# Earlier start for the first tile (first-layer result handed over in two halves), reordered second-round loads, and a re-sequenced vector-engine tail

A Trainium2 kernel in raw Bass, reviewed for correctness before it was run.

## The reference

~~~python
import numpy as np
import jax
import jax.numpy as jnp
def _softmax(x, axis=-1):
    return jax.nn.softmax(x, axis=axis)
def _gelu(x):
    return jax.nn.gelu(x, approximate=True)
def _silu(x):
    return jax.nn.silu(x)
def _sigmoid(x):
    return jax.nn.sigmoid(x)
def _layernorm(x, axis=-1, eps=1e-05):
    m = jnp.mean(x, axis=axis, keepdims=True)
    v = jnp.var(x, axis=axis, keepdims=True)
    return (x - m) / jnp.sqrt(v + eps)
def _scatter_add(tgt, idx, src, axis=0):
    return tgt.at[idx].add(src)
def _segment_sum(src, seg, n):
    return jax.ops.segment_sum(src, seg, n)
kernel_name = 'mk_cond_resid_d2_seqx_r4_1a746b'
def setup_inputs(seed: int=0):
    np.random.seed(seed)
    _w = jnp.asarray
    def _rec_inputs():
        import jax
        import jax.numpy as jnp
        _rk = jax.random.key(seed)
        x = -7.109e-05 + 0.9999 * jax.random.normal(jax.random.fold_in(_rk, 1), (32, 64, 512), jnp.float32)
        _lenS = 64 - jax.random.randint(jax.random.fold_in(_rk, 7), (32,), 0, max(1, 64 // 4) + 1, jnp.int32)
        _lenS2 = 64 - jax.random.randint(jax.random.fold_in(_rk, 8), (32,), 0, max(1, 64 // 4) + 1, jnp.int32)
        itok_B_1_198 = jax.random.randint(jax.random.fold_in(_rk, 11), (32,), 1, 199, jnp.int32)
        itok_B_0_6 = jax.random.randint(jax.random.fold_in(_rk, 12), (32,), 0, 7, jnp.int32)
        return (x, itok_B_1_198, itok_B_0_6)
    x, itok_B_1_198, itok_B_0_6 = _rec_inputs()
    def _L0_cond_setup():
        import jax, jax.numpy as jnp
        import numpy as np
        B, C, T = (128, 64, 512)
        S, D = (200, 64)
        key = jax.random.key(seed)
        k1, k2, k3 = jax.random.split(key, 3)
        x = jax.random.normal(k1, (B, C, T), dtype=jnp.float32)
        conditions = jax.random.randint(k2, (B,), 0, S, dtype=jnp.int64)
        weights = jax.random.normal(k3, (S, C, D), dtype=jnp.float32) / jnp.sqrt(jnp.float32(C))
        return {'x': x, 'conditions': conditions, 'weights': weights}
    _L0_cond_all = _L0_cond_setup()
    _L0_cond_in = {k: v for k, v in _L0_cond_all.items() if k in ('weights',)}
    del _L0_cond_all
    def _L1_cond_setup():
        import jax, jax.numpy as jnp
        import numpy as np
        B, T, D_IN, D_OUT = (16, 512, 512, 512)
        N_ADAPTERS, RANK = (8, 16)
        key = jax.random.key(seed)
        k_x, k_w, k_a, k_b, k_s, k_idx = jax.random.split(key, 6)
        x = jax.random.normal(k_x, (B, T, D_IN), dtype=jnp.float32)
        W = jax.random.normal(k_w, (D_OUT, D_IN), dtype=jnp.float32) * (1.0 / np.sqrt(D_IN))
        A = jax.random.normal(k_a, (N_ADAPTERS, RANK, D_IN), dtype=jnp.float32) * 0.02
        Bm = jax.random.normal(k_b, (N_ADAPTERS, D_OUT, RANK), dtype=jnp.float32) * 0.02
        scalings = jnp.ones((N_ADAPTERS,), dtype=jnp.float32)
        adapter_idx = jax.random.randint(k_idx, (B,), 0, N_ADAPTERS, dtype=jnp.int32)
        return {'x': x, 'W': W, 'A': A, 'Bm': Bm, 'scalings': scalings, 'adapter_idx': adapter_idx}
    _L1_cond_all = _L1_cond_setup()
    _L1_cond_in = {k: v for k, v in _L1_cond_all.items() if k in ('W', 'A', 'Bm', 'scalings')}
    del _L1_cond_all
    return {'x': x, 'itok_B_1_198': itok_B_1_198, 'itok_B_0_6': itok_B_0_6, 'L0_cond_weights': _L0_cond_in['weights'], 'L1_cond_W': _L1_cond_in['W'], 'L1_cond_A': _L1_cond_in['A'], 'L1_cond_Bm': _L1_cond_in['Bm'], 'L1_cond_scalings': _L1_cond_in['scalings']}
def reference(x, itok_B_1_198, itok_B_0_6, L0_cond_weights, L1_cond_W, L1_cond_A, L1_cond_Bm, L1_cond_scalings):
    import jax
    import jax.numpy as jnp
    def _L0_cond_ref(x, conditions, weights):
        import jax, jax.numpy as jnp
        import numpy as np
        B, C, T = (128, 64, 512)
        S, D = (200, 64)
        w = weights[conditions]
        return jnp.einsum('bct,bcd->bdt', x, w)
    def _L1_cond_ref(x, W, A, Bm, scalings, adapter_idx):
        import jax, jax.numpy as jnp
        import numpy as np
        B, T, D_IN, D_OUT = (16, 512, 512, 512)
        N_ADAPTERS, RANK = (8, 16)
        H = jnp.einsum('btd,od->bto', x, W)
        A_b = A[adapter_idx]
        B_b = Bm[adapter_idx]
        s_b = scalings[adapter_idx]
        xa = jnp.einsum('btd,brd->btr', x, A_b)
        delta = jnp.einsum('btr,bor->bto', xa, B_b)
        delta = jax.lax.stop_gradient(delta * s_b[:, None, None])
        return H + delta
    x = x + _L0_cond_ref(x, itok_B_1_198, L0_cond_weights)
    x = x + _L1_cond_ref(x, L1_cond_W, L1_cond_A, L1_cond_Bm, L1_cond_scalings, itok_B_0_6)
    return x
_drawn_inputs = setup_inputs
def setup_inputs(seed=0):
    import zlib
    import numpy as np
    out = dict(_drawn_inputs(seed))
    spreads = {'L1_cond_scalings': (1.0, 0.2)}
    factors = {}
    for name, (base, spread) in spreads.items():
        noise = np.random.default_rng([zlib.crc32(name.encode()), seed]).standard_normal(out[name].shape)
        drawn = base * np.exp(spread * noise) if base else spread * noise
        out[name] = jnp.asarray(drawn.astype(out[name].dtype))
    for name, factor in factors.items():
        out[name] = (out[name] * factor).astype(out[name].dtype)
    return out
~~~

## The kernel before

This version passed the check below.

~~~python
from contextlib import ExitStack
import concourse.bass as bass
from concourse import mybir
def adapted_residual_kernel(nc, x, indices, w0, w_t, a_t, b_t, scalings, b_parts, out):
    fp32 = mybir.dt.float32
    fp32r = mybir.dt.float32r
    int32 = mybir.dt.int32
    ALU = mybir.AluOpType
    ACT = mybir.ActivationFunctionType
    ds = bass.ds
    SAMPLES, C, T = x.shape
    P = 128
    PER = P // C
    TILES = SAMPLES // PER
    PAIRS = TILES // 2
    K = T // P
    ADAPTERS, RANK, OUT = b_t.shape
    AC = PER * RANK
    ROW = AC + OUT + AC
    HALF = (OUT + AC) // 2
    GROUPS = 4
    BANK = 512
    TURN = 6
    WARM_UP = 18
    FIRST = (AC, 0)
    OUT0 = (HALF, HALF - AC)
    SKIP0 = (0, AC)
    LOW_RANK_AT = ((1, HALF - AC), (0, 0))
    ctx = ExitStack()
    with ctx:
        def sb(name, shape, dt):
            return ctx.enter_context(nc.sbuf_tensor(name, shape, dt))
        def ps(name, shape):
            return ctx.enter_context(nc.psum_tensor(name, shape, fp32))
        def sem(name):
            return ctx.enter_context(nc.semaphore(name))
        index_sb = sb("index_sb", [1, 2, SAMPLES], int32)
        x_sb = sb("x_sb", [P, 2, T], fp32)
        w0_sb = sb("w0_sb", [P, 2, P], fp32)
        ident = sb("ident", [P, P], fp32)
        w_raw = sb("w_raw", [P, K, OUT], fp32)
        moving = sb("moving", [P, 2, K, ROW], fp32r)
        a_raw = sb("a_raw", [P, ADAPTERS, K * RANK], fp32)
        a_table = sb("a_table", [P, ADAPTERS, 2, K * RANK], fp32r)
        scale_sb = sb("scale_sb", [P, 1], fp32)
        b_raw = sb("b_raw", [P, OUT], fp32)
        b_split = sb("b_split", [P, 2, OUT], fp32r)
        b_table = sb("b_table", [C, ADAPTERS, OUT], fp32)
        b_stack = sb("b_stack", [P, 2, OUT], fp32r)
        y_high = sb("y_high", [P, 2, K * P], fp32r)
        y_low = sb("y_low", [P, 2, K * P], fp32r)
        warm = sb("warm", [1, 2], fp32)
        mask = sb("mask", [P, AC], fp32)
        low_rank = sb("low_rank", [P, AC], fp32)
        low_rank_split = sb("low_rank_split", [P, P], fp32r)
        low_rank_t = sb("low_rank_t", [P, 2, P], fp32r)
        out_sb = sb("out_sb", [P, TILES, OUT], fp32)
        y_ps = [ps(f"y_ps{i}", [P, K * P]) for i in range(2)]
        acc_ps = [[ps(f"acc_ps{i}_{j}", [P, BANK]) for j in range(2)] for i in range(2)]
        turn_ps = ps("turn_ps", [P, P])
        warm_ps = ps("warm_ps", [P, P])
        index_loaded = sem("index_loaded")
        tile_loaded = [sem("even_tile_loaded"), sem("odd_tile_loaded")]
        w_loaded = [sem(f"w_loaded{i}") for i in range(2)]
        a_loaded = sem("a_loaded")
        b_loaded = sem("b_loaded")
        w0_cleared = sem("w0_cleared")
        ident_step = sem("ident_step")
        ident_ready = sem("ident_ready")
        warm_ready = sem("warm_ready")
        mask_ready = sem("mask_ready")
        split_cleared = sem("split_cleared")
        w_diag = sem("w_diag")
        w_high_ready = sem("w_high_ready")
        w_low_ready = sem("w_low_ready")
        a_high_ready = sem("a_high_ready")
        a_ready = sem("a_ready")
        b_high_ready = sem("b_high_ready")
        b_low_ready = sem("b_low_ready")
        b_part_stored = [sem("b_high_stored"), sem("b_low_stored")]
        b_table_loaded = [sem("b_table_loaded"), sem("b_table_twins_loaded")]
        w0_ready = sem("w0_ready")
        a_cols_ready = sem("a_cols_ready")
        b_stack_ready = sem("b_stack_ready")
        b_twins_ready = sem("b_twins_ready")
        last_bank0_done = sem("last_bank0_done")
        y_done = sem("y_done")
        y_high_ready = sem("y_high_ready")
        y_low_ready = sem("y_low_ready")
        main_done = sem("main_done")
        low_rank_done = sem("low_rank_done")
        masked = sem("masked")
        split_high = sem("split_high")
        split_ready = sem("split_ready")
        turned = sem("turned")
        low_rank_ready = sem("low_rank_ready")
        acc_done = sem("acc_done")
        out0_ready = sem("out0_ready")
        out1_ready = sem("out1_ready")
        stored = sem("stored")
        LOADED = 16 * (1 + PER)
        block = ctx.enter_context(nc.Block())
        def read_indices(eng, kind, t, count):
            _, values = nc.values_load_multi_w_load_instructions(
                index_sb[0:1, kind, ds(PER * t, PER)], engines=(eng.engine,), min_val=0, max_val=count - 1)
            return values
        @block.sync
        def _(sync):
            sync.dma_start(index_sb[:], indices.rearrange("(a i) n -> a i n", a=1)).then_inc(index_loaded, 16)
            def load_x(t, odd):
                sync.dma_start(x_sb[:, odd, :], x[ds(PER * t, PER), :, :].rearrange("s c l -> (s c) l"),
                               ).then_inc(tile_loaded[odd], 16)
            def w0_of(t):
                return read_indices(sync, 0, t, w0.shape[0])
            def load_w0(which, odd):
                for s in range(PER):
                    sync.dma_start(w0_sb[s * C:(s + 1) * C, odd, s * C:(s + 1) * C],
                                   w0[ds(which[s], 1), :, :].rearrange("a c d -> (a c) d"),
                                   ).then_inc(tile_loaded[odd], 16)
            load_x(0, 0)
            sync.wait_ge(index_loaded, 16)
            sync.wait_ge(w0_cleared, 1)
            load_w0(w0_of(0), 0)
            load_x(1, 1)
            load_w0(w0_of(1), 1)
            sync.dma_start(b_raw[:], b_t.rearrange("a r n -> (a r) n")).then_inc(b_loaded, 16)
            sync.dma_start(scale_sb[:], scalings.rearrange("(a n) -> a n", n=1).to_broadcast([ADAPTERS, RANK]),
                           ).then_inc(b_loaded, 16)
            second = [w0_of(2), w0_of(3)]
            for odd in range(2):
                sync.wait_ge(y_done, 1 + odd)
                load_w0(second[odd], odd)
                load_x(2 + odd, odd)
            for twins in range(2):
                for part in range(2):
                    sync.wait_ge(b_part_stored[part], 16)
                    g = 2 * twins + part
                    sync.dma_start(b_table[g * RANK:(g + 1) * RANK, :, :], b_parts[part].rearrange("a r n -> r a n"),
                                   ).then_inc(b_table_loaded[twins], 16)
            with sync.Fori(2, PAIRS) as n:
                for odd in range(2):
                    sync.wait_ge(y_done, 2 * n + odd - 1)
                    load_x(2 * n + odd, odd)
                    load_w0(w0_of(2 * n + odd), odd)
            last, odd = TILES - 1, 1
            sync.wait_ge(out1_ready, TILES)
            sync.dma_start(out[PER * last:, :, OUT0[odd]:].rearrange("s c l -> (s c) l"),
                           out_sb[:, last, OUT0[odd]:]).then_inc(stored, 16)
        @block.gpsimd
        def _(pool):
            nc.gpsimd.memset(ident[:], 0.0).then_inc(ident_step, 1)
            nc.gpsimd.memset(w0_sb[:], 0.0).then_inc(w0_cleared, 1)
            pool.wait_ge(ident_step, 1)
            nc.gpsimd.affine_select(out=ident[:], in_=ident[:], compare_op=ALU.not_equal, fill=1.0,
                                    base=0, pattern=[[-1, P]], channel_multiplier=1).then_inc(ident_ready, 1)
            pool.wait_ge(ident_ready, 1)
            def add_identity(turn, odd):
                pool.wait_ge(tile_loaded[odd], LOADED * (turn + 1))
                nc.gpsimd.tensor_tensor(out=w0_sb[:, odd, :], in0=w0_sb[:, odd, :], in1=ident[:],
                                        op=ALU.add).then_inc(w0_ready, 1)
            def adapters_of(t):
                return read_indices(pool, 1, t, ADAPTERS)
            def take_a(which, t, odd, first=False):
                at = 0 if odd else AC + OUT
                if not first:
                    pool.wait_ge(main_done, t - 1)
                for s in range(PER):
                    dst = moving[:, :, :, at + s * RANK:at + (s + 1) * RANK].rearrange("p h k r -> p (h k) r")
                    src = a_table[:, ds(which[s], 1), :, :].rearrange("p a h (k r) -> p (a h k) r", k=K)
                    nc.gpsimd.tensor_copy(dst, src.bitcast(fp32)).then_inc(a_cols_ready, 1)
            pool.wait_ge(index_loaded, 16)
            first = [adapters_of(0), adapters_of(1)]
            add_identity(0, 0)
            pool.wait_ge(a_ready, 1)
            take_a(first[0], 0, 0, first=True)
            add_identity(0, 1)
            take_a(first[1], 1, 1, first=True)
            with pool.Fori(1, PAIRS) as n:
                add_identity(n, 0)
                take_a(adapters_of(2 * n), 2 * n, 0)
                add_identity(n, 1)
                take_a(adapters_of(2 * n + 1), 2 * n + 1, 1)
        @block.scalar
        def _(act):
            def load_w(j):
                act.dma_start(w_raw[:, 2 * j:2 * j + 2, :],
                              w_t[2 * j * P:2 * (j + 1) * P, :].rearrange("(k p) n -> p k n", p=P),
                              ).then_inc(w_loaded[j], 16)
            load_w(0)
            act.dma_start(a_raw[:], a_t).then_inc(a_loaded, 16)
            load_w(1)
            act.wait_ge(warm_ready, 1)
            nc.scalar.activation(warm[0:1, 1:2], warm[0:1, 0:1], ACT.Copy)
            def high_of_y(t, odd):
                act.wait_ge(y_done, t + 1)
                nc.scalar.activation(y_high[:, odd, :], y_ps[odd][:], ACT.Copy).then_inc(y_high_ready, 1)
            def copy_bank0(t, odd):
                act.wait_ge(acc_done, t + 1)
                nc.scalar.activation(
                    out_sb[:, ds(t, 1), 0:OUT0[odd]].rearrange("p a n -> p (a n)"),
                    acc_ps[odd][0][:, SKIP0[odd]:SKIP0[odd] + OUT0[odd]], ACT.Copy).then_inc(out0_ready, 1)
            def store(t):
                act.wait_ge(out1_ready, t + 1)
                act.wait_ge(out0_ready, t + 1)
                act.dma_start(out[ds(PER * t, PER), :, :].rearrange("(a s) c l -> (s c) a l", a=1),
                              out_sb[:, ds(t, 1), :]).then_inc(stored, 16)
            for k in range(K):
                act.wait_ge(w_diag, k + 1)
                nc.scalar.activation(moving[:, 0, k, AC:AC + OUT], w_raw[:, k, :], ACT.Copy).then_inc(w_high_ready, 1)
            high_of_y(0, 0)
            def store_b(part):
                act.dma_start(b_parts[part].rearrange("a r n -> (a r) n"),
                              b_split[:, part, :].bitcast(fp32)).then_inc(b_part_stored[part], 16)
            act.wait_ge(b_loaded, 16 * 2)
            nc.scalar.activation(b_split[:, 0, :], b_raw[:], ACT.Copy, scale=scale_sb[:, 0:1]).then_inc(b_high_ready, 1)
            act.wait_ge(b_high_ready, 1)
            store_b(0)
            act.wait_ge(b_low_ready, 1)
            store_b(1)
            high_of_y(1, 1)
            first = [read_indices(act, 1, t, ADAPTERS) for t in range(2)]
            high_of_y(2, 0)
            act.wait_ge(b_table_loaded[0], 16 * 2)
            for t in range(2):
                for s in range(PER):
                    nc.scalar.activation(b_stack[s * C + C // 2:(s + 1) * C, t, :],
                                         b_table[0:C // 2, ds(first[t][s], 1), :].rearrange("p a n -> p (a n)"),
                                         ACT.Copy).then_inc(b_twins_ready, 1)
            copy_bank0(0, 0)
            high_of_y(3, 1)
            copy_bank0(1, 1)
            with act.Fori(1, PAIRS - 1) as n:
                high_of_y(2 * n + 2, 0)
                store(2 * n - 2)
                copy_bank0(2 * n, 0)
                high_of_y(2 * n + 3, 1)
                store(2 * n - 1)
                copy_bank0(2 * n + 1, 1)
            store(TILES - 4)
            store(TILES - 3)
            copy_bank0(TILES - 2, 0)
            store(TILES - 2)
            last, odd = TILES - 1, 1
            act.wait_ge(last_bank0_done, 1)
            nc.scalar.activation(out_sb[:, last, 0:OUT0[odd]],
                                 acc_ps[odd][0][:, SKIP0[odd]:SKIP0[odd] + OUT0[odd]],
                                 ACT.Copy).then_inc(out0_ready, 1)
            act.wait_ge(out0_ready, TILES)
            act.dma_start(out[PER * last:, :, 0:OUT0[odd]].rearrange("s c l -> (s c) l"),
                          out_sb[:, last, 0:OUT0[odd]]).then_inc(stored, 16)
            act.wait_ge(stored, 16 * (TILES + 1))
        @block.vector
        def _(dve):
            nc.vector.memset(warm[:], 0.0).then_inc(warm_ready, 1)
            nc.vector.memset(mask[:], 0.0).then_inc(mask_ready, 1)
            nc.vector.memset(low_rank_split[:].bitcast(fp32), 0.0).then_inc(split_cleared, 1)
            dve.wait_ge(mask_ready, 1)
            for s in range(PER):
                nc.vector.memset(mask[s * C:(s + 1) * C, s * RANK:(s + 1) * RANK], 1.0).then_inc(mask_ready, 1)
            def low_of_y(t, odd):
                dve.wait_ge(y_high_ready, t + 1)
                nc.vector.tensor_tensor(out=y_low[:, odd, :], in0=y_ps[odd][:],
                                        in1=y_high[:, odd, :].bitcast(fp32),
                                        op=ALU.subtract).then_inc(y_low_ready, 1)
            def low_rank_part(t, odd):
                bank, at = LOW_RANK_AT[odd]
                dve.wait_ge(low_rank_done, t + 1)
                nc.vector.tensor_tensor(out=low_rank[:], in0=acc_ps[odd][bank][:, at:at + AC], in1=mask[:],
                                        op=ALU.mult).then_inc(masked, 1)
                parts = low_rank_split[:].rearrange("p (s h b r) -> p h s b r", s=PER, b=2, h=2)
                whole = low_rank[:].rearrange("p (s b r) -> p s b r", s=PER, b=1).to_broadcast([P, PER, 2, RANK])
                dve.wait_ge(masked, t + 1)
                nc.vector.tensor_copy(parts[:, 0], whole).then_inc(split_high, 1)
                dve.wait_ge(split_high, t + 1)
                nc.vector.tensor_tensor(out=parts[:, 1], in0=whole, in1=parts[:, 0].bitcast(fp32),
                                        op=ALU.subtract).then_inc(split_ready, 1)
            def take_turned(t, odd):
                dve.wait_ge(turned, t + 1)
                nc.vector.tensor_copy(low_rank_t[:, odd, :], turn_ps[:]).then_inc(low_rank_ready, 1)
            def copy_bank1(t, odd):
                dve.wait_ge(acc_done, t + 1)
                nc.vector.tensor_copy(out_sb[:, ds(t, 1), OUT0[odd]:OUT].rearrange("p a n -> p (a n)"),
                                      acc_ps[odd][1][:, 0:OUT - OUT0[odd]]).then_inc(out1_ready, 1)
            def adapters_of(t):
                return read_indices(dve, 1, t, ADAPTERS)
            def take_b(which, odd, rows=C):
                for s in range(PER):
                    nc.vector.tensor_copy(b_stack[s * C:s * C + rows, odd, :],
                                          b_table[0:rows, ds(which[s], 1), :].rearrange("p a n -> p (a n)"),
                                          ).then_inc(b_stack_ready, 1)
            def low_of_w(k):
                dve.wait_ge(w_high_ready, k + 1)
                nc.vector.tensor_tensor(out=moving[:, 1, k, AC:AC + OUT], in0=w_raw[:, k, :],
                                        in1=moving[:, 0, k, AC:AC + OUT].bitcast(fp32),
                                        op=ALU.subtract).then_inc(w_low_ready, 1)
            def add_diagonal(j):
                dve.wait_ge(w_loaded[j], 16)
                for k in (2 * j, 2 * j + 1):
                    diag = w_raw[:, k, k * P:(k + 1) * P]
                    nc.vector.tensor_tensor(out=diag, in0=diag, in1=ident[:], op=ALU.add).then_inc(w_diag, 1)
            dve.wait_ge(ident_ready, 1)
            dve.wait_ge(index_loaded, 16)
            first = [adapters_of(0), adapters_of(1)]
            add_diagonal(0)
            low_of_w(0)
            dve.wait_ge(a_loaded, 16)
            nc.vector.tensor_copy(a_table[:, :, 0, :], a_raw[:]).then_inc(a_high_ready, 1)
            dve.wait_ge(a_high_ready, 1)
            nc.vector.tensor_tensor(out=a_table[:, :, 1, :], in0=a_raw[:],
                                    in1=a_table[:, :, 0, :].bitcast(fp32),
                                    op=ALU.subtract).then_inc(a_ready, 1)
            add_diagonal(1)
            for k in range(1, K):
                low_of_w(k)
            low_of_y(0, 0)
            dve.wait_ge(b_high_ready, 1)
            nc.vector.scalar_tensor_tensor(out=b_split[:, 1, :], in0=b_raw[:], scalar=scale_sb[:, 0:1],
                                           in1=b_split[:, 0, :].bitcast(fp32),
                                           op0=ALU.mult, op1=ALU.subtract).then_inc(b_low_ready, 1)
            dve.wait_ge(mask_ready, 1 + PER)
            dve.wait_ge(split_cleared, 1)
            low_rank_part(0, 0)
            low_of_y(1, 1)
            first.append(adapters_of(2))
            take_turned(0, 0)
            low_of_y(2, 0)
            low_rank_part(1, 1)
            dve.wait_ge(b_table_loaded[0], 16 * 2)
            take_b(first[0], 0, C // 2)
            take_b(first[1], 1, C // 2)
            take_turned(1, 1)
            copy_bank1(0, 0)
            dve.wait_ge(b_table_loaded[1], 16 * 2)
            take_b(first[2], 0)
            first.append(adapters_of(3))
            low_of_y(3, 1)
            copy_bank1(1, 1)
            take_b(first[3], 1)
            def tile(t, odd):
                low_rank_part(t, odd)
                take_turned(t, odd)
                which = adapters_of(t + 2)
                copy_bank1(t, odd)
                low_of_y(t + 2, odd)
                take_b(which, odd)
            with dve.Fori(1, PAIRS - 1) as n:
                tile(2 * n, 0)
                tile(2 * n + 1, 1)
            for t in (TILES - 2, TILES - 1):
                low_rank_part(t, t % 2)
                take_turned(t, t % 2)
                copy_bank1(t, t % 2)
        @block.tensor
        def _(pe):
            def layer0(t, odd):
                pe.wait_ge(w0_ready, t + 1)
                for k in range(K):
                    last = nc.tensor.matmul(y_ps[odd][:, k * P:(k + 1) * P],
                                            x_sb[:, odd, k * P:(k + 1) * P], w0_sb[:, odd, :],
                                            start=True, stop=True)
                last.then_inc(y_done, 1)
            def main_bank(t, odd, bank, started, before_last_pass=None):
                at = FIRST[odd] + bank * HALF
                for n, (y, part) in enumerate(((y_high, 0), (y_high, 1), (y_low, 0))):
                    if not started and n == 1:
                        pe.wait_ge(w_low_ready, K)
                    if n == 2:
                        pe.wait_ge(y_low_ready, t + 1)
                        if before_last_pass:
                            before_last_pass()
                    for k in range(K):
                        ins = nc.tensor.matmul(acc_ps[odd][bank][:, 0:HALF], y[:, odd, k * P:(k + 1) * P],
                                               moving[:, part, k, at:at + HALF],
                                               start=(n == 0 and k == 0), stop=(n == 2 and k == K - 1))
                return ins
            def delta(t, odd, last=False):
                pe.wait_ge(low_rank_ready, t + 1)
                pe.wait_ge(b_stack_ready, PER * (t + 1))
                bank0 = nc.tensor.matmul(acc_ps[odd][0][:, SKIP0[odd]:SKIP0[odd] + OUT0[odd]],
                                         low_rank_t[:, odd, :], b_stack[:, odd, 0:OUT0[odd]],
                                         start=False, stop=True, skip_group_check=True)
                if last:
                    bank0.then_inc(last_bank0_done, 1)
                nc.tensor.matmul(acc_ps[odd][1][:, 0:OUT - OUT0[odd]], low_rank_t[:, odd, :],
                                 b_stack[:, odd, OUT0[odd]:OUT], start=False, stop=True,
                                 skip_group_check=True).then_inc(acc_done, 1)
            def layer1(t, odd, started=True, between=None, before_last_pass=None):
                pe.wait_ge(y_high_ready, t + 1)
                pe.wait_ge(a_cols_ready, PER * (t + 1))
                if started:
                    pe.wait_ge(out0_ready, t - 1)
                    pe.wait_ge(out1_ready, t - 1)
                else:
                    pe.wait_ge(w_high_ready, K)
                with_a = LOW_RANK_AT[odd][0]
                main_bank(t, odd, with_a, started).then_inc(low_rank_done, 1)
                if between:
                    between()
                main_bank(t, odd, 1 - with_a, True, before_last_pass).then_inc(main_done, 1)
            def turn(t):
                pe.wait_ge(split_ready, t + 1)
                nc.tensor.transpose(turn_ps[:], low_rank_split[:].bitcast(fp32), ident[:]).then_inc(turned, 1)
            def tile(t, odd):
                layer1(t, odd)
                turn(t)
                layer0(t + 2, odd)
                delta(t, odd)
            pe.wait_ge(ident_ready, 1)
            for _ in range(WARM_UP):
                nc.tensor.matmul(warm_ps[:], ident[:], ident[:], start=True, stop=True)
            layer0(0, 0)
            layer1(0, 0, started=False, between=lambda: layer0(1, 1))
            turn(0)
            layer0(2, 0)
            layer1(1, 1, started=False)
            turn(1)
            pe.wait_ge(b_twins_ready, PER)
            delta(0, 0)
            layer0(3, 1)
            pe.wait_ge(b_twins_ready, PER * 2)
            delta(1, 1)
            with pe.Fori(2, TILES - 2, TURN) as first:
                for j in range(TURN):
                    tile(first + j, j % 2)
            last = TILES - 1
            layer1(last - 1, 0)
            turn(last - 1)
            layer1(last, 1, between=lambda: delta(last - 1, 0), before_last_pass=lambda: turn(last))
            delta(last, 1, last=True)
def kernel(x, itok_B_1_198, itok_B_0_6, L0_cond_weights, L1_cond_W, L1_cond_A, L1_cond_Bm, L1_cond_scalings):
    import numpy as np
    import concourse.bacc as bacc
    from concourse import mybir as mb
    from concourse.bass_utils import run_bass_kernel_spmd
    n_adapters, rank, d_in = L1_cond_A.shape
    P = 128
    K = d_in // P
    arrays = {
        "x": np.asarray(x),
        "indices": np.stack([np.asarray(itok_B_1_198), np.asarray(itok_B_0_6)]),
        "w0": np.asarray(L0_cond_weights),
        "w_t": np.asarray(L1_cond_W).T,
        "a_t": np.asarray(L1_cond_A).reshape(n_adapters, rank, K, P).transpose(3, 0, 2, 1).reshape(P, n_adapters, K * rank),
        "b_t": np.asarray(L1_cond_Bm).transpose(0, 2, 1),
        "scalings": np.asarray(L1_cond_scalings),
    }
    arrays = {name: np.ascontiguousarray(a) for name, a in arrays.items()}
    nc = bacc.Bacc("TRN2", target_bir_lowering=False, num_devices=1)
    args = [nc.dram_tensor(name, a.shape, mb.dt.from_np(a.dtype), kind="ExternalInput").ap()
            for name, a in arrays.items()]
    args.append(nc.dram_tensor("b_parts", (2,) + arrays["b_t"].shape, mb.dt.float32, kind="Internal").ap())
    args.append(nc.dram_tensor("out", arrays["x"].shape, mb.dt.float32, kind="ExternalOutput").ap())
    adapted_residual_kernel(nc, *args)
    result = run_bass_kernel_spmd(nc, [arrays], core_ids=[0])
    return result.results[0]["out"]
~~~

## The change

The change shortens the start and end of the pipeline. The first tile's first-layer product is handed to ScalarE in two halves, so rounding `y_high` can begin before all four first-layer matmuls are done, and the first main matmuls before the second half is rounded. The second-round `x` loads are issued ahead of the weight gathers. In the tail, VectorE prepares the last tile's low-rank part before it copies out the previous tile's bank, so the final transpose waits less.

~~~diff
--- before.py
+++ after.py
@@ -84,9 +84,11 @@
         b_stack_ready = sem("b_stack_ready")
         b_twins_ready = sem("b_twins_ready")
         last_bank0_done = sem("last_bank0_done")
         y_done = sem("y_done")
+        y_half_done = sem("y_half_done")
         y_high_ready = sem("y_high_ready")
+        y_half_high_ready = sem("y_half_high_ready")
         y_low_ready = sem("y_low_ready")
         main_done = sem("main_done")
         low_rank_done = sem("low_rank_done")
         masked = sem("masked")
@@ -128,10 +130,10 @@
                            ).then_inc(b_loaded, 16)
             second = [w0_of(2), w0_of(3)]
             for odd in range(2):
                 sync.wait_ge(y_done, 1 + odd)
+                load_x(2 + odd, odd)
                 load_w0(second[odd], odd)
-                load_x(2 + odd, odd)
             for twins in range(2):
                 for part in range(2):
                     sync.wait_ge(b_part_stored[part], 16)
                     g = 2 * twins + part
@@ -206,9 +208,14 @@
                               out_sb[:, ds(t, 1), :]).then_inc(stored, 16)
             for k in range(K):
                 act.wait_ge(w_diag, k + 1)
                 nc.scalar.activation(moving[:, 0, k, AC:AC + OUT], w_raw[:, k, :], ACT.Copy).then_inc(w_high_ready, 1)
-            high_of_y(0, 0)
+            act.wait_ge(y_half_done, 1)
+            nc.scalar.activation(y_high[:, 0, 0:K // 2 * P], y_ps[0][:, 0:K // 2 * P],
+                                 ACT.Copy).then_inc(y_half_high_ready, 1)
+            act.wait_ge(y_done, 1)
+            nc.scalar.activation(y_high[:, 0, K // 2 * P:], y_ps[0][:, K // 2 * P:],
+                                 ACT.Copy).then_inc(y_high_ready, 1)
             def store_b(part):
                 act.dma_start(b_parts[part].rearrange("a r n -> (a r) n"),
                               b_split[:, part, :].bitcast(fp32)).then_inc(b_part_stored[part], 16)
             act.wait_ge(b_loaded, 16 * 2)
@@ -345,20 +352,24 @@
                 take_b(which, odd)
             with dve.Fori(1, PAIRS - 1) as n:
                 tile(2 * n, 0)
                 tile(2 * n + 1, 1)
-            for t in (TILES - 2, TILES - 1):
-                low_rank_part(t, t % 2)
-                take_turned(t, t % 2)
-                copy_bank1(t, t % 2)
+            low_rank_part(TILES - 2, 0)
+            take_turned(TILES - 2, 0)
+            low_rank_part(TILES - 1, 1)
+            copy_bank1(TILES - 2, 0)
+            take_turned(TILES - 1, 1)
+            copy_bank1(TILES - 1, 1)
         @block.tensor
         def _(pe):
-            def layer0(t, odd):
+            def layer0(t, odd, halves=False):
                 pe.wait_ge(w0_ready, t + 1)
                 for k in range(K):
                     last = nc.tensor.matmul(y_ps[odd][:, k * P:(k + 1) * P],
                                             x_sb[:, odd, k * P:(k + 1) * P], w0_sb[:, odd, :],
                                             start=True, stop=True)
+                    if halves and k == K // 2 - 1:
+                        last.then_inc(y_half_done, 1)
                 last.then_inc(y_done, 1)
             def main_bank(t, odd, bank, started, before_last_pass=None):
                 at = FIRST[odd] + bank * HALF
                 for n, (y, part) in enumerate(((y_high, 0), (y_high, 1), (y_low, 0))):
@@ -368,8 +379,10 @@
                         pe.wait_ge(y_low_ready, t + 1)
                         if before_last_pass:
                             before_last_pass()
                     for k in range(K):
+                        if not started and t == 0 and n == 0 and k == K // 2:
+                            pe.wait_ge(y_high_ready, 1)
                         ins = nc.tensor.matmul(acc_ps[odd][bank][:, 0:HALF], y[:, odd, k * P:(k + 1) * P],
                                                moving[:, part, k, at:at + HALF],
                                                start=(n == 0 and k == 0), stop=(n == 2 and k == K - 1))
                 return ins
@@ -384,9 +397,12 @@
                 nc.tensor.matmul(acc_ps[odd][1][:, 0:OUT - OUT0[odd]], low_rank_t[:, odd, :],
                                  b_stack[:, odd, OUT0[odd]:OUT], start=False, stop=True,
                                  skip_group_check=True).then_inc(acc_done, 1)
             def layer1(t, odd, started=True, between=None, before_last_pass=None):
-                pe.wait_ge(y_high_ready, t + 1)
+                if not started and t == 0:
+                    pe.wait_ge(y_half_high_ready, 1)
+                else:
+                    pe.wait_ge(y_high_ready, t + 1)
                 pe.wait_ge(a_cols_ready, PER * (t + 1))
                 if started:
                     pe.wait_ge(out0_ready, t - 1)
                     pe.wait_ge(out1_ready, t - 1)
@@ -407,9 +423,9 @@
                 delta(t, odd)
             pe.wait_ge(ident_ready, 1)
             for _ in range(WARM_UP):
                 nc.tensor.matmul(warm_ps[:], ident[:], ident[:], start=True, stop=True)
-            layer0(0, 0)
+            layer0(0, 0, halves=True)
             layer1(0, 0, started=False, between=lambda: layer0(1, 1))
             turn(0)
             layer0(2, 0)
             layer1(1, 1, started=False)
~~~

## The check

The check is the build for the chip, then a run in the instruction-level simulator with its race detector on. The run must end, and the outputs must be finite and agree with the reference within bounds. The ways it can end:

A. it passes
B. a data race: two accesses to the same memory (SBUF, PSUM or DRAM) that nothing orders, a PSUM bank conflict among them
C. a semaphore race: a wait that different increments can meet, or an increment or clear that is not ordered with a wait and can change what the wait sees
D. deadlock or hang: instructions wait on each other for ever, whether the build finds the cycle, the simulator stops, or the run times out
E. NaN or inf turns up in an output or on the way
F. wrong values: finite, but they differ from the reference by more than the check allows
G. a read of memory that was never written or still holds another tile's data, or an access out of bounds
H. the build refuses the kernel: no space, an operand or instruction that the hardware rules do not allow, or a check of the builder such as low-precision accumulation
I. the chip stops the program with an error

## The review, before the run

**Half handover of `y_ps[0]` (riskiest).**
- `y_ps` is built as `ps(f"y_ps{i}", [P, K * P])`. With T = 512, K is 4, so each tensor is 512 fp32 per partition. That is 2 KiB, exactly one PSUM bank.
- `layer0(0, 0, halves=True)` runs four matmuls into columns 0–127, 128–255, 256–383 and 384–511. The k = 1 matmul raises `y_half_done`, and PE goes straight on to k = 2 and k = 3 with no wait.
- ScalarE passes `act.wait_ge(y_half_done, 1)` and reads `y_ps[0][:, 0:K // 2 * P]`, columns 0–255 on all 128 partitions.
- The two engines touch disjoint bytes but the same bank and the same four quadrants. The only later edge is `y_done`, which ScalarE awaits after this read, and PE waits for nothing from ScalarE before k = 2.
- So a PE write and a ScalarE read of one bank are unordered. The Trainium skill's PSUM page says disjoint columns do not help: any two engines on one bank × quadrant collide, with an error and wrong data for the reader.
- Arrival time could hide the overlap, since ScalarE first makes four `w_raw` copies. No semaphore forces it to arrive late.
- Elsewhere the kernel keeps engines on separate banks. `low_rank_part` reads the bank finished first while PE fills the other one. The last bank-0 copy waits for `last_bank0_done` while PE writes bank 1.

**`y_high` and its consumers.**
- PE waits `y_half_high_ready >= 1` before k = 0 and 1, which read columns 0–255. It waits `y_high_ready >= 1` at `k == K // 2` of the first pass. This is correct for bytes.
- `y_high_ready` still rises once per tile, because only the second half increments it. `low_of_y(0, 0)` waits for 1, which the later ScalarE instruction raises after the first half in engine order.
- `layer1(1, 1, started=False)` takes the else branch and waits for 2. Safe.
- `start=True` on k = 2 and 3 clears written bits, not data. Each column block is a closed group, so values are unaffected.

**Load order on SyncE.**
- `load_x(2 + odd, odd)` still follows `wait_ge(y_done, 1 + odd)`, so tile `odd` no longer reads `x_sb[:, odd]` or `w0_sb[:, odd]`.
- `add_identity` waits for the full total, `LOADED * (turn + 1)` = 48, 96, …, so order within a round is irrelevant. The next round's increments begin only after `y_done`. Safe.

**VectorE tail (TILES = 16).**
- The order is now part 14, turned 14, part 15, copy 14, turned 15, copy 15.
- `low_rank_part(15)` needs `low_rank_done >= 16`. PE raises it after the first bank of `layer1(15)`, before `delta(14)`.
- `layer1(15)` needs only `out0_ready` and `out1_ready >= 14`, so it does not wait for copy 14. There is no cycle.
- `copy_bank1(14)` then waits for `acc_done >= 15`, raised by `delta(14)`. `delta(14)` needs `low_rank_ready >= 15`, which is already issued.
- `turn(15)` overwrites `turn_ps` after `split_ready >= 16`, and `delta(14)` has already waited for `take_turned(14)`.
- `low_rank_split` is rewritten only after `turned >= 15`.
- `out1_ready` still rises in tile order, so `store(14)` and the final SyncE store see the right counts. Safe.

**Deadlock at the start.** `layer0(0)` depends only on loads and `w0_ready`, so `y_half_done` always arrives. The new waits are one-way.

**Shapes, space, numerics.** `K // 2 * P` is 256, and the two copies cover 0–512 exactly. No tensor is added, only two semaphores. The rounding and split arithmetic is unchanged.

The place that deserves the least trust is the first-half ScalarE read of `y_ps[0]` beside PE's k = 2 and 3 writes. A safe version would put the halves in different banks, or wait for `y_done`.

Chances: A 19, B 73, C 2, D 2, E 0.5, F 1, G 1, H 1, I 0.5.

Forecast: B

## The result

The version failed with a data race.

~~~text
PsumBankConflict: PSUM bank conflict (core 0): Activation READ(y_ps0) and the earlier PE WRITE(y_ps0) both use PSUM bank 0, partitions 0-31, and nothing orders them: the earlier instruction is PE instruction #22 and engine Activation is only synchronized with PE instructions through #20. Two engines may not access one 2048-byte PSUM bank within the same 32-partition quadrant at the same time, reads included and whether or not their bytes overlap (here partitions 0-127 on PE and 0-127 on Activation): the bank is one single-ported RAM per partition and the hardware does not arbitrate. On trn2 the NEFF runs to completion and NRT reports TRAINIUM_NC_ERROR_TYPE_PSUM_COLLISION (NRT_EXEC_COMPLETED_WITH_ERR, code 1004), a colliding read can return corrupted data and a colliding Activation or DVE write is mostly dropped; measured for every pairing of a PE write, an Activation read or write and a DVE read or write in one block, clean across quadrants and across banks. Order the two with a semaphore wait, or put them on different banks. (neuron-cc's scheduler fences such pairs, in a pass concourse does not run; Tile serializes the accesses to each PSUM bank.)
Prior Instruction I-1037 :  PE Matmult out=[dt.float32@y_ps0_set+384:[[512, 128], [1, 128]]] in=[dt.float32@w0_sb_set:[[256, 128], [1, 128]], dt.float32@x_sb_set+384:[[1024, 128], [1, 128]]] start_tensor_calc=True stop_tensor_calc=True tile_size=(128, 128) tile_position=(0, 0)  update:S[y_done]++1
Current Instruction I-486 : ACT Activation wait:S[y_half_done]>=1 out=[dt.float32r@y_high_set:[[1024, 128], [1, 256]]] in=[dt.float32@y_ps0_set:[[512, 128], [1, 256]], 0, 1, 0] func=ActivationFunctionType.Copy  update:S[y_half_high_ready]++1
~~~

## The repair

A later version passed the same check. Against the failing version:

~~~diff
--- before.py
+++ after.py
@@ -58,7 +58,7 @@
         y_ps = [ps(f"y_ps{i}", [P, K * P]) for i in range(2)]
         acc_ps = [[ps(f"acc_ps{i}_{j}", [P, BANK]) for j in range(2)] for i in range(2)]
         turn_ps = ps("turn_ps", [P, P])
-        warm_ps = ps("warm_ps", [P, P])
+        start_ps = ps("start_ps", [P, K // 2 * P])
         index_loaded = sem("index_loaded")
         tile_loaded = [sem("even_tile_loaded"), sem("odd_tile_loaded")]
         w_loaded = [sem(f"w_loaded{i}") for i in range(2)]
@@ -88,6 +88,7 @@
         y_half_done = sem("y_half_done")
         y_high_ready = sem("y_high_ready")
         y_half_high_ready = sem("y_half_high_ready")
+        y_half_low_ready = sem("y_half_low_ready")
         y_low_ready = sem("y_low_ready")
         main_done = sem("main_done")
         low_rank_done = sem("low_rank_done")
@@ -210,7 +211,7 @@
                 act.wait_ge(w_diag, k + 1)
                 nc.scalar.activation(moving[:, 0, k, AC:AC + OUT], w_raw[:, k, :], ACT.Copy).then_inc(w_high_ready, 1)
             act.wait_ge(y_half_done, 1)
-            nc.scalar.activation(y_high[:, 0, 0:K // 2 * P], y_ps[0][:, 0:K // 2 * P],
+            nc.scalar.activation(y_high[:, 0, 0:K // 2 * P], start_ps[:],
                                  ACT.Copy).then_inc(y_half_high_ready, 1)
             act.wait_ge(y_done, 1)
             nc.scalar.activation(y_high[:, 0, K // 2 * P:], y_ps[0][:, K // 2 * P:],
@@ -319,7 +320,14 @@
             add_diagonal(1)
             for k in range(1, K):
                 low_of_w(k)
-            low_of_y(0, 0)
+            dve.wait_ge(y_half_high_ready, 1)
+            nc.vector.tensor_tensor(out=y_low[:, 0, 0:K // 2 * P], in0=start_ps[:],
+                                    in1=y_high[:, 0, 0:K // 2 * P].bitcast(fp32),
+                                    op=ALU.subtract).then_inc(y_half_low_ready, 1)
+            dve.wait_ge(y_high_ready, 1)
+            nc.vector.tensor_tensor(out=y_low[:, 0, K // 2 * P:], in0=y_ps[0][:, K // 2 * P:],
+                                    in1=y_high[:, 0, K // 2 * P:].bitcast(fp32),
+                                    op=ALU.subtract).then_inc(y_low_ready, 1)
             dve.wait_ge(b_high_ready, 1)
             nc.vector.scalar_tensor_tensor(out=b_split[:, 1, :], in0=b_raw[:], scalar=scale_sb[:, 0:1],
                                            in1=b_split[:, 0, :].bitcast(fp32),
@@ -364,7 +372,8 @@
             def layer0(t, odd, halves=False):
                 pe.wait_ge(w0_ready, t + 1)
                 for k in range(K):
-                    last = nc.tensor.matmul(y_ps[odd][:, k * P:(k + 1) * P],
+                    y_bank = start_ps if halves and k < K // 2 else y_ps[odd]
+                    last = nc.tensor.matmul(y_bank[:, k * P:(k + 1) * P],
                                             x_sb[:, odd, k * P:(k + 1) * P], w0_sb[:, odd, :],
                                             start=True, stop=True)
                     if halves and k == K // 2 - 1:
@@ -376,6 +385,8 @@
                     if not started and n == 1:
                         pe.wait_ge(w_low_ready, K)
                     if n == 2:
+                        if not started and t == 0:
+                            pe.wait_ge(y_half_low_ready, 1)
                         pe.wait_ge(y_low_ready, t + 1)
                         if before_last_pass:
                             before_last_pass()
@@ -423,7 +434,7 @@
                 delta(t, odd)
             pe.wait_ge(ident_ready, 1)
             for _ in range(WARM_UP):
-                nc.tensor.matmul(warm_ps[:], ident[:], ident[:], start=True, stop=True)
+                nc.tensor.matmul(start_ps[:, 0:P], ident[:], ident[:], start=True, stop=True)
             layer0(0, 0, halves=True)
             layer1(0, 0, started=False, between=lambda: layer0(1, 1))
             turn(0)
~~~

## Which parts matter

Each of these was run through the same check:

- only the part of the repair at lines 91 to 91 (from `y_low_ready = sem("y_low_ready")`) of the failing version: failed with a data race, as before
- the repair without its part at lines 213 to 213 (from `nc.scalar.activation(y_high[:, 0, 0:K // 2 * P], y_ps[0][:, 0:K // 2 *`) of the failing version: read memory that it had not written, or went out of bounds ("RuntimeError: Attempt to read data for psum tensor y_ps0 (id: 1) accessed memory that's uninitialized")
- the repair without its part at lines 322 to 322 (from `low_of_y(0, 0)`) of the failing version: read memory that it had not written, or went out of bounds ("RuntimeError: Attempt to read data for psum tensor y_ps0 (id: 1) accessed memory that's partially uninitialized")
- the repair without its part at lines 367 to 367 (from `last = nc.tensor.matmul(y_ps[odd][:, k * P:(k + 1) * P],`) of the failing version: read memory that it had not written, or went out of bounds ("RuntimeError: Attempt to read data for psum tensor start_ps (id: 8) accessed memory that's partially uninitialized")

## Why

**The fault.** `y_ps[0]` is declared as `ps(f"y_ps{i}", [P, K * P])`. With K = 4 and P = 128 that is 512 fp32 per partition, or 2048 bytes: one whole PSUM bank. The change lets ScalarE read the first half of that bank while TensorE may still be writing the second half.

On TensorE, `layer0(0, 0, halves=True)` issues four matmuls into the bank. The one for k = 1 carries `last.then_inc(y_half_done, 1)`, and the loop goes on to k = 2 and k = 3 with no wait. On ScalarE, `act.wait_ge(y_half_done, 1)` is followed at once by the copy from `y_ps[0][:, 0:K // 2 * P]`. ScalarE's wait on `y_done` comes after that copy. Its earlier waits in this block are on `warm_ready` and `w_diag`, neither of which TensorE raises.

**The message by count.** The warm-up issues 18 matmuls. The four of `layer0` are then numbers 19 to 22, so k = 1 is 20 and k = 3 is 22. This fits "only synchronized with PE instructions through #20" and "PE instruction #22". The printed write goes to `y_ps0_set+384`, which is the k = 3 block, and updates `y_done`. The printed read covers 256 columns from column 0. The bytes are disjoint, but the bank and the quadrants are the same, and the checker says that bytes do not matter. The k = 2 matmul, number 21, is equally unordered, though the message names only one.

The version before had `high_of_y(0, 0)`, which waited for `y_done`. The read then followed all four matmuls.

**The repair.** It puts the two halves in different tensors. `y_bank = start_ps if halves and k < K // 2 else y_ps[odd]` sends k = 0 and 1 to `start_ps`, and ScalarE's first copy reads `start_ps[:]`. TensorE's k = 2 and 3 still write `y_ps[0]`, which ScalarE reads only after `y_done`. The early start is kept and the unordered pair no longer shares a bank. This is a cure, not a silencing.

The first half now has a new home, so its other reader must move as well. VectorE's `low_of_y(0, 0)` becomes two subtractions, one from `start_ps` after `y_half_high_ready` and one from `y_ps[0]` after `y_high_ready`. The single-part runs bear this out:

- Without the change to ScalarE's copy, the read of `y_ps0` meets uninitialized memory.
- Without the change to VectorE's subtraction, the read of `y_ps0` is partially uninitialized.
- Without the change to the matmul's target, the read of `start_ps` is partially uninitialized. Only the warm-up has written it, in columns 0 to 127.

So these three parts belong together. Declaring `y_half_low_ready` alone leaves the race as before.

`start_ps` takes the place of `warm_ps`, which held only warm-up products that nothing reads. The warm-up now writes `start_ps[:, 0:P]`, ahead of `layer0` on the same engine. The kernel has eight PSUM tensors before and after the repair.

The reordered loads, the VectorE tail and the wait at `k == K // 2` are unchanged by the repair and have nothing to do with the failure.

**Not settled.** No run drops only `pe.wait_ge(y_half_low_ready, 1)`, so the evidence does not show whether the later wait on `y_low_ready` would have been enough. Moving `act.wait_ge(y_done, 1)` ahead of both copies should also remove the race, at the price of the early start (not run).

## On a chip

It can do harm on a chip. By the Trainium skill's PSUM page, a TensorE write and a ScalarE read that meet in one bank and quadrant raise `PSUM_COLLISION` (status 1004) and mostly return wrong data to the reader, even at disjoint columns. Whether the two would meet in time here was not measured; the code only shows that nothing prevents it.

## The review in hindsight

The review was right in letter, place and mechanism. The deciding step was sizing `y_ps` in bytes, "exactly one PSUM bank", and then asking what holds TensorE back after the k = 1 matmul: "PE waits for nothing from ScalarE before k = 2". It also set aside the comfort that ScalarE may arrive late, because "No semaphore forces it to arrive late", and it did not accept disjoint columns as safety.

The one gap is in the remedy. "A safe version would put the halves in different banks" is what the repair does, but the review did not say that `low_of_y(0, 0)` reads all 512 columns of `y_ps[0]` and would have to be split too. The run without that part failed on a partially uninitialized read of `y_ps0`.

## What to carry to other kernels

When a change hands a PSUM result over in parts, work out the bytes per partition and see whether the parts share a 2 KiB bank and a quadrant. If they do, a semaphore on the first part does not protect its reader from the writes of the next part, whatever columns they use. Either keep the wait for the last write, or make the writer of the next part wait for the reader of the first, or put the parts in different banks or quadrants. If a part moves to another tensor, list every reader of the old one and move each of them with it.
